# Routed-expert graph layer with batch norm, then biased multi-head attention over graphs

A Trainium2 kernel in raw Bass, and a series of changes to it. Each change is traced through the code, then its result is given.

The first block routes each graph to one of the experts, multiplies it by that expert's weights on PE, and sums values and squares per expert for a batch norm. Its last steps fold those sums into `bn`, spread them over all partitions with matmuls into banks of `ps`, and copy them to `tab` on ACT. The second block runs a software pipeline over quads of four graphs: batch norm and first layer, projections, scores with an adjacency bias, softmax, output and a second norm. Five engine programs run at once in each block. Explicit semaphores such as `spread`, `tab_set`, `rows_set` and `bn_applied` order their uses of SBUF and of the eight PSUM banks.

## The inputs

The reference program's inputs, by name, type and shape:

~~~text
x: float32 [128, 64, 512]
adj: float32 [128, 64, 64]
L0_gnn_router_w: float32 [512, 4]
L0_gnn_router_b: float32 [4]
L0_gnn_expert_w: float32 [4, 512, 512]
L0_gnn_bn_gamma: float32 [4, 512]
L0_gnn_bn_beta: float32 [4, 512]
L1_gnn_Wq: float32 [512, 512]
L1_gnn_Wk: float32 [512, 512]
L1_gnn_Wv: float32 [512, 512]
L1_gnn_Wo: float32 [512, 512]
~~~

## The kernel

This version passes the check below. Parts that the changes do not touch are left out, as marked.

~~~python
from contextlib import ExitStack
import numpy as np
import concourse.bass as bass
from concourse import mybir
from concourse.bass import ds
F32 = mybir.dt.float32
F32R = mybir.dt.float32r
I32 = mybir.dt.int32
ALU = mybir.AluOpType
ACT = mybir.ActivationFunctionType
AX = mybir.AxisListType
P = 128
RING1 = 4
RINGZ = 4
EPS = 1e-5
class Quad:
    def __init__(self, k, i=None, unroll=1):
        self.k, self.i, self.unroll = k, i, unroll
    def __add__(self, n):
        return Quad(self.k + n, self.i, self.unroll)
    def value(self, per_quad, extra=0):
        if self.i is None:
            return per_quad * self.k + extra
        return self.i * (per_quad * self.unroll) + (per_quad * self.k + extra)
# ... lines 25 to 28 left out
    def slot(self, n):
        return self.k % n
    def half(self):
        return Quad(self.k // 2, self.i, self.unroll // 2)
    def before(self, n):
        return self.i is None and self.k < n
def steps(eng, body, first, loop_from, loop_to, last, unroll):
    for s in range(first, loop_from):
        body(Quad(s))
    assert (loop_to - loop_from) % unroll == 0
    if loop_to > loop_from:
        with eng.Fori(0, (loop_to - loop_from) // unroll) as i:
            for u in range(unroll):
                body(Quad(loop_from + u, i, unroll))
    for s in range(loop_to, last + 1):
        body(Quad(s))
def graph_layers(nc, x, adj, adjT, router_w, router_b, expert_w, gammaT, betaT, wqT, wkT, wvT, woT, out):
    B, N, D = x.shape
    E = expert_w.shape[0]
    H = 16
    HD = D // H
    C = D // P
    HC = P // HD
    NQ = B // 4
    SLOTS = B + E
    TILES = SLOTS // 2
    YG = C * N
    BIG = max(B + 1, P + 1) * YG
    SCALE = float(D) ** -0.5
# ... lines 58 to 62 left out
    z_dram = nc.dram_tensor("z_scratch", [B + SLOTS, N, D], F32, kind="Internal").ap()
    z_q = z_dram[0:B].rearrange("(q t g) n d -> q (g n) t d", t=2, g=2)
    outer = ExitStack()
    with outer:
        def sem(name):
            return outer.enter_context(nc.semaphore(name))
        ps = outer.enter_context(nc.psum_tensor("ps", [P, 8, 512], F32))
        def sb(stack, name, shape, dt=F32):
            return stack.enter_context(nc.sbuf_tensor(name, shape, dt))
# ... lines 72 to 95 left out
        def load_zx(sp, q):
            row = ds(q.value(1), 1)
            sp.dma_start(zx[:, 0, :, :], z_q[row].rearrange("a p t d -> (a p) t d")).then_inc(zx_loaded, 16)
            sp.dma_start(zx[:, 1, :, :], x_q[row].rearrange("a p t d -> (a p) t d")).then_inc(zx_loaded, 16)
        with ExitStack() as st:
            x_in = [big[:, (NQ - RING1 + m) * 4 * YG:(NQ - RING1 + m + 1) * 4 * YG].rearrange("p (t d) -> p t d", t=2)
# ... lines 102 to 130 left out
            before = early[0:B, at:at + B]
            slot_id = early[:, at + B:at + B + SLOTS]
            slot_of = early[0:B, 0:SLOTS]
            same = early[0:B, SLOTS:SLOTS + B]
            empty = early[0:1, SLOTS + B:2 * SLOTS + B]
            tile_word = sb(st, "tile_word", [1, TILES], I32)
            place = sb(st, "place", [1, SLOTS], I32)
            tile_expert = sb(st, "tile_expert", [1, TILES], I32)
            inv_count = sb(st, "inv_count", [P, 2, E])
            bn = sb(st, "bn", [P, 4, C, E])
            psY = [ps[:, 2 * m:2 * m + 2, :].rearrange("p b (c n) -> p (b c) n", c=2) for m in range(4)]
            psZ = [ps[:, t, :] for t in range(2)]
            psT1 = [ps[:, 2 + k, :].rearrange("p (c e r) -> p c e r", c=C, e=E) for k in range(2)]
            psTab = [ps[:, bank, :] for bank in (4, 5, 6, 7, 0, 1)]
            psRow = ps[:, 2, :]
            psSmall = ps[:, 3, :]
            psSum = ps[:, 4:8, :]
            w_loaded = [sem(f"w_loaded{p}") for p in range(2)]
            w_high = sem("w_high")
            w_low = sem("w_low")
            small_loaded = sem("small_loaded")
            x_loaded = [sem(f"x_loaded{m}") for m in range(RING1)]
            adj_loaded1 = [sem(f"adj_loaded1_{m}") for m in range(RING1 // 2)]
# ... lines 154 to 184 left out
            NJ = TILES // 2
            w_rows = expert_w.rearrange("e (c p) d -> (e c) p d", p=P)
            wh_c, wl_c = (w.rearrange("p e c d -> p (e c) d") for w in (w_h, w_l))
            NW = E * C
            PIECES = min(NW, NQ // 2)
            assert NQ % 4 == 0
            def graph_cols(q, t):
                return big[:, ds(q.value(4 * YG, 2 * t * YG), 2 * YG)].rearrange("p (g c n) -> p c g n", g=2, c=C)
            def keep_y(eng, op, q, t):
                eng.wait_ge(y_done, q.value(2, t + 1))
                src = psY[2 * q.slot(2) + t]
                op(xsum[:, :, ds(q.value(4, 2 * t), 2)], src[:, :, P:P + 2]).then_inc(y_kept[t], 1)
                op(graph_cols(q, t), src[:, :, 0:P].rearrange("p c (g n) -> p c g n", g=2)).then_inc(y_kept[t], 1)
            def act_copy(dst, src):
                return nc.scalar.activation(dst, src, ACT.Copy)
            def with_pieces(keep, split):
                def step(q):
                    keep(q)
                    if q.slot(2) == 1 and (q.i is not None or q.k // 2 < NW):
                        split(q.half())
                return step
            def row(tensor, reg):
                return tensor[:, ds(reg, 1), :].rearrange("p a d -> p (a d)")
            def expert_of(eng, j, t):
                return eng.value_load(tile_expert[0:1, ds(j.value(2, t), 1)], min_val=0, max_val=E - 1)
            def z_slot(j, t):
                return 2 * j.slot(2) + t
            def y_half(g):
                return big[:, ds(g * YG, YG)].rearrange("p (c n) -> p c n", c=C)
            def word_of(eng, j, t):
                return eng.value_load(tile_word[0:1, ds(j.value(2, t), 1)], min_val=0, max_val=B * 257 + (E - 1) * 65536)
            def graphs_in(word):
                return [nc.s_assert_within(g % 256, 0, B, skip_runtime_bounds_check_because="a graph's number or B was packed")
                        for g in (word, word // 256)]
            with nc.Block() as block:
                @block.sync
                def _(sp):
                    def load_x(q):
                        p = q.slot(RING1)
                        sp.dma_start(x_in[p], x_q[ds(q.value(1), 1)].rearrange("a p t d -> (a p) t d")).then_inc(x_loaded[p], 16)
                    def load_adj(q):
                        p = q.slot(RING1)
# ... lines 227 to 243 left out
                    sp.dma_start(rw[:], router_w.rearrange("(c p) e -> p c e", p=P)).then_inc(small_loaded, 16)
                    sp.dma_start(rb[:], router_b.rearrange("(a e) -> a e", a=1).to_broadcast([B, E])).then_inc(small_loaded, 16)
                    sp.dma_start(gT[:], gammaT.rearrange("(c p) e -> p c e", p=P)).then_inc(small_loaded, 16)
                    sp.dma_start(bT[:], betaT.rearrange("(c p) e -> p c e", p=P)).then_inc(small_loaded, 16)
                    def step(q):
                        sp.wait_ge(y_done, q.value(2, 2))
                        load_x(q + RING1)
                        if q.slot(2) == 1:
                            load_adj(q + (RING1 - 1))
                            load_weights(q.half() + 2)
# ... lines 254 to 275 left out
                def _(pool):
                    nc.gpsimd.memset(ident[:], 0.0).then_inc(ids, 1)
                    nc.gpsimd.memset(before, 0.0).then_inc(ids, 1)
                    nc.gpsimd.iota(slot_id_i[:], pattern=[[1, SLOTS]], base=0, channel_multiplier=0).then_inc(ids, 1)
                    nc.gpsimd.iota(graph_id_i[:], pattern=[[0, 1]], base=-B, channel_multiplier=1).then_inc(ids, 1)
                    pool.wait_ge(ids, 4)
                    nc.gpsimd.affine_select(out=ident[:], in_=ident[:], compare_op=ALU.not_equal, fill=1.0,
                                            base=0, pattern=[[-1, P]], channel_multiplier=1).then_inc(ids, 1)
                    nc.gpsimd.affine_select(out=before, in_=before, compare_op=ALU.is_ge, fill=1.0,
                                            base=0, pattern=[[1, B]], channel_multiplier=-1).then_inc(ids, 1)
                    nc.gpsimd.memset(minus_half[:], -0.5).then_inc(ids, 1)
                    pool.wait_ge(w_low, NW)
                    nc.gpsimd.memset(z_sums[:], 0.0).then_inc(z_sums_zeroed, 1)
                    pool.wait_ge(sorted_, 4)
                    pool.wait_ge(z_sums_zeroed, 1)
                    def add_z(j):
                        for t in range(2):
                            e = expert_of(pool, j, t)
                            pool.wait_ge(z_copied, j.value(2, t + 1))
                            if not (j.before(1) and t == 0):
                                pool.wait_ge(z_summed, j.value(2, t))
                            sums = row(z_sums, e)
                            nc.gpsimd.tensor_tensor(sums, sums, zs[:, z_slot(j, t), :], ALU.add).then_inc(z_summed, 1)
                    steps(pool, add_z, 0, 3, NJ, NJ - 1, 2)
                    pool.wait_ge(yl_done, 4 * NJ)
                    pool.wait_ge(yh_done, 4 * NJ)
                    nc.gpsimd.memset(kz[0], 0.0).then_inc(zeroed, 1)
                    pool.wait_ge(bn_step, 3)
                    pool.wait_ge(ids, 7)
                    nc.gpsimd.tensor_tensor(bn[:, 1, :, :], bn[:, 1, :, :],
                                            minus_half[:].rearrange("p (c e) -> p c e", c=C), ALU.pow).then_inc(bn_root, 1)
                    for zeros in (kz[1], *vz):
                        nc.gpsimd.memset(zeros, 0.0).then_inc(zeroed, 1)
                    pool.wait_ge(zeroed, 4)
                @block.scalar
                def _(act):
                    def keep(q):
                        keep_y(act, act_copy, q, 0)
                    def high_part(n):
                        act.wait_ge(w_loaded[n.slot(2)], n.turn(2, 16, 16))
                        act_copy(row(wh_c, n.value(1)), raw[:, n.slot(2), :]).then_inc(w_high, 1)
                    steps(act, with_pieces(keep, high_part), 0, 0, NQ, NQ - 1, 4)
                    for n in range(PIECES, NW):
                        high_part(Quad(n))
                    act.wait_ge(sorted_, 4)
                    act.wait_ge(y_kept[0], 2 * NQ)
                    act.wait_ge(y_kept[1], 2 * NQ)
                    def y_high(j, t):
                        g = graphs_in(word_of(act, j, t))
                        if not j.before(1):
                            act.wait_ge(z_done, j.value(2, t - 1))
                        for h in range(2):
                            act_copy(yh[:, t, :, h * N:(h + 1) * N], y_half(g[h])).then_inc(yh_done, 1)
                    def z_out(j, t):
                        act.wait_ge(z_done, j.value(2, t + 1))
                        if not j.before(2):
                            act.wait_ge(z_stored[z_slot(j, t)], j.turn(2, 32))
                            act.wait_ge(z_summed, j.value(2, t - 3))
                        act_copy(zs[:, z_slot(j, t), :], psZ[t]).then_inc(z_copied, 1)
                        act.wait_ge(z_copied, j.value(2, t + 1))
                        if not (j.before(1) and t == 0):
                            act.wait_ge(squares_summed, j.value(2, t))
                        nc.scalar.activation(square[:], zs[:, z_slot(j, t), :], ACT.Square).then_inc(z_squared, 1)
                    def step(j):
                        for t in range(2):
                            y_high(j, t)
                            if not j.before(1):
                                z_out(j + -1, t)
                    steps(act, step, 0, 3, NJ, NJ - 1, 2)
                    for t in range(2):
                        z_out(Quad(NJ - 1), t)
                    act.wait_ge(squares_summed, TILES)
                    act_copy(square_sums[:, 0:2, :], psSum[:, 0:2, :]).then_inc(sums_set, 1)
                    def proj_high_part(m):
                        act.wait_ge(raw2_loaded[m], 16)
                        act_copy(w_h[:, m, :, :], raw2[:, m, :, :]).then_inc(proj_high, 1)
                    act.wait_ge(z_done, TILES)
                    act.wait_ge(rows_done, 1)
                    act_copy(rows[:, 0, :], ps[:, 0, :]).then_inc(rows_set, 1)
                    for m in range(4):
                        proj_high_part(m)
                    for k in range(2):
                        for e in range(E):
                            act.wait_ge(spread, k * E + e + 1)
                            act_copy(tab[:, k, e, :], psTab[(k * E + e) % 6]).then_inc(tab_set, 1)
                @block.vector
                def _(dve):
                    nc.vector.memset(aT, 0.0).then_inc(consts1, 1)
                    dve.wait_ge(consts1, 1)
                    for g in range(2):
                        ins = nc.vector.memset(aT[g * N:(g + 1) * N, :, :, P + g:P + g + 1], 1.0)
                    ins.then_inc(aT_ready, 1)
                    nc.vector.memset(ones[:], 1.0)
                    for e in range(E):
# ... lines 370 to 381 left out
                    def link(ins):
                        chain[0] += 1
                        ins.then_inc(route, 1)
                        dve.wait_ge(route, chain[0])
# ... lines 386 to 406 left out
                    link(nc.vector.scalar_tensor_tensor(out=same, in0=psRow[0:B, 0:B], scalar=ecol[:, 1:2], in1=before,
                                                        op0=ALU.is_equal, op1=ALU.mult))
                    link(nc.vector.tensor_reduce(rank[:, 0:1], same, AX.X, ALU.add))
                    link(nc.vector.tensor_scalar(even_i[:], psRow[0:B, B:B + E], 1.0, None, ALU.add))
                    link(nc.vector.tensor_scalar(even_i[:], even_i[:], 1, 1, ALU.logical_shift_right, ALU.logical_shift_left))
                    link(nc.vector.tensor_copy(even[:], even_i[:]))
                    link(nc.vector.scalar_tensor_tensor(out=even[:], in0=eid[0:B, 0, :], scalar=ecol[:, 0:1], in1=even[:],
                                                        op0=ALU.is_lt, op1=ALU.mult))
                    link(nc.vector.tensor_reduce(rank[:, 1:2], even[:], AX.X, ALU.add))
                    link(nc.vector.tensor_tensor(rank[:, 2:3], rank[:, 0:1], rank[:, 1:2], ALU.add))
                    link(nc.vector.tensor_scalar(slot_of, slot_id[0:B, :], rank[:, 2:3], None, ALU.is_equal))
                    link(nc.vector.tensor_scalar(inv_count[:, 0, :], psRow[:, B:B + E], float(N), 1.0, ALU.mult, ALU.max))
                    link(nc.vector.reciprocal(inv_count[:, 1, :], inv_count[:, 0, :]))
                    nc.vector.memset(psSum[:, 2:4, :], 0.0).then_inc(square_sums_zeroed, 1)
                    dve.wait_ge(route_pe, 2)
                    nc.vector.tensor_scalar(tile_word[:], psSmall[0:1, SLOTS + TILES:SLOTS + 2 * TILES], float(B * 257), None,
                                            ALU.add).then_inc(sorted_, 1)
                    link(nc.vector.tensor_scalar(empty, slot_id[0:1, :], float(B), None, ALU.add))
                    link(nc.vector.scalar_tensor_tensor(out=empty, in0=psSmall[0:1, 0:SLOTS], scalar=0.0, in1=empty,
                                                        op0=ALU.is_equal, op1=ALU.mult))
                    nc.vector.scalar_tensor_tensor(out=place[:], in0=psSmall[0:1, 0:SLOTS], scalar=float(B), in1=empty,
                                                   op0=ALU.add, op1=ALU.max).then_inc(sorted_, 1)
                    nc.vector.tensor_copy(tile_expert[:], psSmall[0:1, SLOTS:SLOTS + TILES]).then_inc(sorted_, 1)
                    dve.wait_ge(sorted_, 4)
                    dve.wait_ge(square_sums_zeroed, 2)
                    def y_low(j, t):
                        word = word_of(dve, j, t)
                        g = graphs_in(word)
                        for h in range(2):
                            dve.wait_ge(yh_done, j.value(4, 2 * t + h + 1))
                            half = slice(h * N, (h + 1) * N)
                            nc.vector.tensor_tensor(yl[:, t, :, half], y_half(g[h]), yh[:, t, :, half], ALU.subtract).then_inc(yl_done, 1)
                        return word // 65536
                    def add_squares(j, t, e):
# ... lines 441 to 445 left out
                    def step(j):
                        for t in range(2):
                            e = y_low(j, t)
                            if not j.before(1):
                                add_squares(j + -1, t, e)
# ... lines 451 to 455 left out
                    at = [0]
                    def bn_link(ins):
                        at[0] += 1
                        ins.then_inc(bn_step, 1)
                        dve.wait_ge(bn_step, at[0])
                    def low_part(m):
                        dve.wait_ge(proj_high, m + 1)
                        nc.vector.tensor_tensor(w_l[:, m, :, :], raw2[:, m, :, :], w_h[:, m, :, :], ALU.subtract).then_inc(proj_low, 1)
                    dve.wait_ge(rows_done, 2)
                    nc.vector.tensor_copy(rows[:, 1, :], ps[:, 1, :]).then_inc(rows_set, 1)
                    dve.wait_ge(folded, 1)
                    by_expert = inv_count[:, 1, :].unsqueeze(1).to_broadcast([P, C, E])
                    nc.vector.tensor_tensor(bn[:, 0, :, :], psT1[0][:, :, :, 0], by_expert, ALU.mult)
                    bn_link(nc.vector.tensor_tensor(bn[:, 1, :, :], psT1[1][:, :, :, 0], by_expert, ALU.mult))
                    bn_link(nc.vector.tensor_tensor(bn[:, 2, :, :], bn[:, 0, :, :], bn[:, 0, :, :], ALU.mult))
                    flat = [bn[:, i, :, :].rearrange("p c e -> p (c e)") for i in range(4)]
                    bn_link(nc.vector.scalar_tensor_tensor(out=flat[1], in0=flat[1], scalar=EPS, in1=flat[2],
                                                           op0=ALU.add, op1=ALU.subtract))
                    low_part(0)
                    dve.wait_ge(bn_root, 1)
                    bn_link(nc.vector.tensor_tensor(bn[:, 2, :, :], bn[:, 1, :, :], gT[:], ALU.mult))
                    bn_link(nc.vector.tensor_tensor(bn[:, 0, :, :], bn[:, 0, :, :], bn[:, 2, :, :], ALU.mult))
                    bn_link(nc.vector.tensor_tensor(bn[:, 3, :, :], bT[:], bn[:, 0, :, :], ALU.subtract))
                    for m in range(1, 4):
                        low_part(m)
                @block.tensor
                def _(pe):
# ... lines 483 to 506 left out
                    pe.matmul(psRow[:, B:B + E], ones[0:B, :].to_broadcast([B, P]), onehot[:], start=True, stop=True,
                              skip_group_check=True).then_inc(route_pe, 1)
                    pe.wait_ge(route, 14)
                    pe.matmul(psSmall[0:1, 0:SLOTS], graph_id[0:B, 0:1], slot_of, start=True, stop=True, skip_group_check=True)
# ... lines 511 to 517 left out
                    pe.matmul(psSmall[0:1, words + 2:words + TILES], ecol[:, 2:3], slot_of[:, 0:SLOTS - 4:2],
                              start=False, stop=True, skip_group_check=True).then_inc(route_pe, 1)
                    pe.wait_ge(sorted_, 4)
                    pe.wait_ge(w_low, NW)
# ... lines 522 to 533 left out
                    def step(j):
                        products(j, 0)
                        products(j, 1)
                    steps(pe, step, 0, 1, NJ, NJ - 1, 4)
                    pe.wait_ge(z_copied, TILES)
                    for k, sums in enumerate((z_sums, square_sums)):
                        if k == 0:
                            pe.wait_ge(z_summed, TILES)
                        else:
                            pe.wait_ge(sums_set, 2)
                        for e in range(E):
                            part_e = slice(e * (P // E), (e + 1) * (P // E))
                            ins = pe.matmul(ps[part_e, k, :], ones[:].to_broadcast([P, P // E]), sums[:, e, :],
                                            start=True, stop=True, skip_group_check=True)
                        ins.then_inc(rows_done, 1)
                    pe.wait_ge(rows_set, 2)
                    for c in range(C):
                        for k in range(2):
                            ins = pe.transpose(psT1[k][:, c, :, :].rearrange("p e r -> p (e r)"), rows[:, k, c * P:(c + 1) * P],
                                               ident[:])
                    ins.then_inc(folded, 1)
                    for k in range(2):
                        pe.wait_ge(bn_step, 4 if k == 0 else 6)
                        for e in range(E):
                            n = k * E + e
                            if n >= 6:
                                pe.wait_ge(tab_set, n - 5)
                            for c in range(C):
                                ins = pe.matmul(psTab[n % 6][:, c * P:(c + 1) * P], bn[:, 2 + k, c, e:e + 1].to_broadcast([P, P]),
                                                ident[:], start=True, stop=True, skip_group_check=True)
                            ins.then_inc(spread, 1)
        with ExitStack() as st:
            x1 = part(4, 2, D)
            qT = [part(C, 2 * P) for p in range(2)]
            sc = part(2, H, N)
            pT = part(H // 2, P)
            o = part(2, D)
            res = part(2, D)
# ... lines 572 to 586 left out
            RING_XT, RING_Q, RING_K, RING_V, RING_OT, RING_O = (1, 2), (3, 4, 5, 6), (7, 8, 9, 10), (11, 13), (12, 15), (14, 0)
            def ring(use):
                return ps[:, use % 4, :]
# ... lines 590 to 603 left out
            o_done = sem("o_done")
            xTh_done = sem("xTh_done")
            q_set = sem("q_set")
            k_set = sem("k_set")
            v_set = sem("v_set")
            exp_done = sem("exp_done")
            pT_set = sem("pT_set")
            oTh_done = sem("oTh_done")
            bn_applied = sem("bn_applied")
            bn_first = [sem(f"bn_first{n}") for n in range(2)]
            root1 = sem("root1")
            root2 = sem("root2")
            shifted = sem("shifted")
            relu_res = sem("relu_res")
            stats1 = sem("stats1")
            aggr1 = sem("aggr1")
            var1 = sem("var1")
            x1_done = sem("x1_done")
            xTl_done = sem("xTl_done")
# ... lines 623 to 629 left out
            o_normed = sem("o_normed")
            oTl_done = sem("oTl_done")
            res_done = sem("res_done")
            stats2 = sem("stats2")
            aggr2 = sem("aggr2")
            var2 = sem("var2")
            out_done = sem("out_done")
            def experts(eng, q, t):
                return [eng.value_load(expert[0:1, ds(q.value(4, 2 * t + g), 1)], min_val=0, max_val=E - 1) for g in range(2)]
            def first_batch_norm(eng, ops, graphs, steps_done):
                todo = [(k, *graph) for graph in graphs for k in range(2)]
                for n, (k, t, g, e) in enumerate(todo):
                    if n:
                        eng.wait_ge(steps_done, n)
                    half = slice(g * N, (g + 1) * N)
                    zt = zx[half, 0, t, :]
                    ins = ops.tensor_tensor(zt, zt, tab[half, k, ds(e, 1), :].rearrange("p a d -> p (a d)"),
                                            (ALU.mult, ALU.add)[k])
                    ins.then_inc(*((steps_done, 1) if n + 1 < len(todo) else (bn_applied, len(todo))))
            def pipeline(eng, body, loop_to=NQ - 1):
                def step(s):
                    body(*(s + n if s.i is not None or 0 <= s.k + n < NQ else None for n in (1, 0, -1, -2)))
                steps(eng, step, -1, 3, loop_to, NQ + 1, 4)
            with nc.Block() as block:
                @block.sync
                def _(sp):
                    def store(q, t):
                        sp.wait_ge(out_done, q.value(2, t + 1))
                        sp.dma_start(out_q[ds(q.value(1), 1), t].rearrange("a p d -> (a p) d"), res[:, t, :]
                                     ).then_inc(out_stored[t], 16)
                    def body(a, b, c, d):
                        if b is not None:
                            if not b.before(1):
                                sp.wait_ge(adj2_done, b.value(1))
                            sp.dma_start(adj_in, adj_q[ds(b.value(1), 1)].rearrange("a p t m -> (a p) t m")
                                         ).then_inc(adj_loaded, 16)
                        if d is not None:
                            store(d, 1)
                        if a is not None and (a.i is not None or a.k + 1 < NQ):
                            sp.wait_ge(relu_res, a.value(2, 2))
                            load_zx(sp, a + 1)
                        if c is not None:
                            store(c, 0)
                    pipeline(sp, body, NQ - 5)
                    for t in range(2):
                        sp.wait_ge(out_stored[t], 16 * NQ)
                @block.gpsimd
                def _(pool):
                    def shift(q, t):
                        if q.i is not None or q.k + 2 < NQ:
                            pool.wait_ge(bn_applied, (q + 2).value(8, 4 * t + 4))
                        pool.wait_ge(max_done, q.value(2, t + 1))
                        pool.wait_ge(absmax_done, q.value(2, t + 1))
                        nc.gpsimd.tensor_tensor(sc[:, t, :, :], sc[:, t, :, :],
                                                mx[:, t, :].unsqueeze(2).to_broadcast([P, H, N]),
                                                ALU.subtract).then_inc(shifted, 1)
                    def batch_norm(q, t):
                        e = experts(pool, q, t)
                        pool.wait_ge(zx_loaded, q.value(32, 32))
                        if q.before(1):
                            first_batch_norm(pool, nc.gpsimd, [(0, g, e[g]) for g in range(2)], bn_first[0])
                            return
                        if t == 1 and not q.before(2):
                            pool.wait_ge(shifted, (q + -2).value(2, 1))
                        for k, op in enumerate((ALU.mult, ALU.add)):
                            for g in range(2):
                                rows = slice(g * N, (g + 1) * N)
                                zt = zx[rows, 0, t, :]
                                if k or g:
                                    pool.wait_ge(bn_applied, q.value(8, 4 * t + 2 * k + g))
                                nc.gpsimd.tensor_tensor(zt, zt, tab[rows, k, ds(e[g], 1), :].rearrange("p a d -> p (a d)"),
                                                        op).then_inc(bn_applied, 1)
                    def root(q, t):
                        pool.wait_ge(var2, q.value(2, t + 1))
                        nc.gpsimd.tensor_tensor(rs2[:, t:t + 1], ve2[:, t:t + 1], minus_half[:, 0:1], ALU.pow).then_inc(root2, 1)
                    def body(a, b, c, d):
                        if a is not None:
                            if not a.before(3):
                                pool.wait_ge(root2, (a + -3).value(2, 1))
                            if not a.before(1):
                                pool.wait_ge(root1, a.value(1))
                            batch_norm(a, 0)
                        if c is not None:
                            shift(c, 0)
                        if a is not None and not a.before(1):
                            batch_norm(a, 1)
                        if d is not None:
                            if a is not None:
                                pool.wait_ge(bn_applied, a.value(8, 8))
                            root(d, 1)
                        if c is not None:
                            shift(c, 1)
                        if a is not None:
                            pool.wait_ge(var1, a.value(1, 1))
                            nc.gpsimd.tensor_tensor(rs1, ve1, minus_half[:, 0:2], ALU.pow).then_inc(root1, 1)
                        if c is not None:
                            root(c, 0)
                    pipeline(pool, body)
# ... lines 728 to 757 left out
                    def exponential(c, t):
                        act.wait_ge(shifted, c.value(2, t + 1))
                        nc.scalar.activation(sc[:, t, :, :], sc[:, t, :, :], ACT.Exp).then_inc(exp_done, 1)
# ... lines 761 to 771 left out
                    def body(a, b, c, d):
                        if b is not None:
                            transposed(b, 0)
                            transposed(b, 1)
                        if c is not None:
                            exponential(c, 0)
                        if b is not None:
                            for c_ in range(C):
                                q_out(b, c_)
                            k_out(b, 0)
                            k_out(b, 1)
                        if c is not None:
                            probs_out(c, 0)
                            exponential(c, 1)
                        if b is not None:
                            k_out(b, 2)
                            k_out(b, 3)
                            v_out(b, 0)
                        if c is not None:
                            probs_out(c, 1)
                            o_transposed(c, 0)
                        if b is not None:
                            v_out(b, 1)
                        if c is not None:
                            o_transposed(c, 1)
                    pipeline(act, body)
                @block.vector
                def _(dve):
                    nc.vector.memset(waiter, 0.0).then_inc(zeros2, 1)
                    dve.wait_ge(zeros2, 1)
                    def first_layer(a):
                        slot = a.slot(4)
                        for t in range(2):
                            dve.wait_ge(bn_applied, a.value(8, 8 if a.before(1) else 4 * t + 4))
                            if not a.before(4):
                                dve.wait_ge(res_done, a.value(2, t - 7))
                            nc.vector.scalar_tensor_tensor(out=x1[:, slot, t, :], in0=zx[:, 0, t, :], scalar=0.0,
                                                           in1=zx[:, 1, t, :], op0=ALU.max, op1=ALU.add).then_inc(relu_res, 1)
                            dve.wait_ge(relu_res, a.value(2, t + 1))
                            nc.vector.bn_stats(st1[:, t, :], x1[:, slot, t, :]).then_inc(stats1, 1)
# ... lines 812 to 827 left out
                    def double_adj(c):
                        dve.wait_ge(adj_loaded, c.value(16, 16))
                        if not c.before(1):
                            dve.wait_ge(biased, c.value(2))
                        nc.vector.tensor_tensor(adj2, adj_in, adj_in, ALU.add).then_inc(adj2_done, 1)
                    def add_bias(c, t):
# ... lines 834 to 839 left out
                        nc.vector.scalar_tensor_tensor(out=sc[:, t, :, :], in0=psS.rearrange("p (h m) -> p h m", m=N), scalar=SCALE,
                                                       in1=adj2[:, t, :].unsqueeze(1).to_broadcast([P, H, N]),
                                                       op0=ALU.mult, op1=ALU.add).then_inc(biased, 1)
                    def maxima(c, t):
                        dve.wait_ge(biased, c.value(2, t + 1))
# ... lines 845 to 848 left out
                        nc.vector.tensor_reduce(amx[:, t, :], sc[:, t, :, :], AX.X, ALU.max,
                                                apply_absolute_value=True).then_inc(absmax_done, 1)
                    def totals(c, t):
                        dve.wait_ge(exp_done, c.value(2, t + 1))
# ... lines 853 to 860 left out
                        nc.vector.scalar_tensor_tensor(out=inv[:, t, :], in0=amx[:, t, :], scalar=0.0, in1=inv[:, t, :],
                                                       op0=ALU.is_gt, op1=ALU.mult).then_inc(inv_done, 1)
                    def normalise(c, t):
                        dve.wait_ge(pv_done, c.value(2, t + 1))
# ... lines 865 to 867 left out
                        for g in range(2):
                            rows = slice(g * N, (g + 1) * N)
                            nc.vector.tensor_tensor(
                                o[rows, t, :].rearrange("p (k j d) -> p k j d", j=2, d=HD),
                                psO[rows, :, g, :].rearrange("p k (j d) -> p k j d", d=HD),
                                inv[rows, t, :].rearrange("p (k j) -> p k j", j=2).unsqueeze(3).to_broadcast([N, H // 2, 2, HD]),
                                ALU.mult).then_inc(o_normed, 1)
                    def o_transposed_low(c, t):
                        dve.wait_ge(oTh_done, c.value(2, t + 1))
# ... lines 877 to 887 left out
                        nc.vector.bn_aggr(ag2[:, t, :], st2[:, t, :]).then_inc(aggr2, 1)
                        dve.wait_ge(aggr2, c.value(2, t + 1))
                        nc.vector.tensor_scalar(ve2[:, t:t + 1], ag2[:, t, 1:2], EPS, None, ALU.add).then_inc(var2, 1)
                    def second_norm(c, t):
                        dve.wait_ge(root2, c.value(2, t + 1))
                        nc.vector.tensor_scalar(res[:, t, :], res[:, t, :], ag2[:, t, 0:1], rs2[:, t:t + 1],
                                                ALU.subtract, ALU.mult).then_inc(out_done, 1)
                    e = experts(dve, Quad(0), 1)
                    dve.wait_ge(zx_loaded, 32)
                    first_batch_norm(dve, nc.vector, [(1, g, e[g]) for g in range(2)], bn_first[1])
                    def body(a, b, c, d):
                        if c is not None:
                            double_adj(c)
                            add_bias(c, 0)
                        if b is not None:
                            transposed_low(b, 0)
                            transposed_low(b, 1)
                        if c is not None:
                            maxima(c, 0)
                        if d is not None:
                            second_residual(d, 1)
                        if c is not None:
                            add_bias(c, 1)
                            maxima(c, 1)
                            totals(c, 0)
                        if d is not None:
                            second_norm(d, 1)
                        if a is not None:
                            first_layer(a)
                        if c is not None:
                            normalise(c, 0)
                            totals(c, 1)
                        if a is not None:
                            first_norm(a)
                        if c is not None:
                            o_transposed_low(c, 0)
                            normalise(c, 1)
                            second_residual(c, 0)
                            o_transposed_low(c, 1)
                            second_norm(c, 0)
                    pipeline(dve, body)
                @block.tensor
                def _(pe):
# ... lines 931 to 970 left out
                    def values(b, t):
                        pe.wait_ge(k_set, b.value(C, 1 if t == 0 else 3))
                        cols = slice(t * P, (t + 1) * P)
                        split_product(ring(RING_V[t]), lambda i: xTh[:, i, cols], lambda i: xTl[:, i, cols],
                                      lambda i: w_h[:, 2, i, :], lambda i: w_l[:, 2, i, :]).then_inc(v_done, 1)
# ... lines 976 to 1004 left out
                    def body(a, b, c, d):
                        if c is not None:
                            scores(c, 0)
                        if b is not None:
                            transposes(b, 0)
                            transposes(b, 1)
                        if d is not None:
                            output(d, 1, (oTl_done, d.value(2, 1)))
                        if c is not None:
                            scores(c, 1)
                        if b is not None:
                            pe.wait_ge(xTl_done, b.value(2, 2))
                            if not b.before(2):
                                free = ((oTl_done, b.value(2, -2)), (res_done, b.value(2, -2)))
                            elif not b.before(1):
                                free = ((v_set, 1), (k_set, 2))
                            else:
                                free = ((xTl_done, 1), (xTl_done, 1))
                            free += ((xTl_done, b.value(2, 1)), (xTl_done, b.value(2, 2)))
                            for c_ in range(C):
                                project(b, 0, c_, RING_Q, q_done, *free[c_])
                            for c_ in range(2):
                                project(b, 1, c_, RING_K, k_done, q_set, b.value(C, c_ + 1))
                        if c is not None:
                            prob_transposes(c, 0)
                        if b is not None:
                            for c_ in range(2, C):
                                project(b, 1, c_, RING_K, k_done, q_set, b.value(C, c_ + 1))
                        if c is not None:
                            attend(c, 0)
                        if b is not None:
                            values(b, 0)
                        if c is not None:
                            prob_transposes(c, 1)
                            o_transposes(c, 0, (k_set, b.value(C, 2)) if b is not None else (res_done, c.value(2)))
                        if b is not None:
                            values(b, 1)
                        if c is not None:
                            attend(c, 1)
                            output(c, 0, (k_set, b.value(C, 4)) if b is not None else (res_done, c.value(2, -1)))
                            o_transposes(c, 1, (v_set, b.value(2, 1)) if b is not None else (oTl_done, c.value(2)))
                    pipeline(pe, body)
_IN = ["x", "adj", "adjT", "router_w", "router_b", "expert_w", "gammaT", "betaT", "wqT", "wkT", "wvT", "woT"]
def kernel(x, adj, L0_gnn_router_w, L0_gnn_router_b, L0_gnn_expert_w, L0_gnn_bn_gamma, L0_gnn_bn_beta,
# ... lines 1049 to 1059 left out
    for name in _IN:
        a = np.ascontiguousarray(laid_out[name])
        arrays[f"in_{name}"] = a
        args.append(nc.dram_tensor(f"in_{name}", a.shape, mybir.dt.from_np(a.dtype), kind="ExternalInput").ap())
    args.append(nc.dram_tensor("out_0", x.shape, F32, kind="ExternalOutput").ap())
# ... lines 1065 to 1068 left out
~~~

## The check

Each version is built for the chip and then run in the instruction-level simulator with its race detector on. The run must end, and the outputs must be finite and agree with the reference within bounds. A version can fail by a data race (a PSUM bank conflict among them), a semaphore race, a deadlock, NaN or inf, wrong values, a read of memory that it has not written, or a refusal by the build. The simulator fills memory that was never written with NaN and refuses most reads of bytes that still belong to an earlier tile.

## Change 1, to the kernel above

~~~diff
--- before.py
+++ after.py
@@ -357,7 +357,7 @@
                     for k in range(2):
                         for e in range(E):
                             act.wait_ge(spread, k * E + e + 1)
-                            act_copy(tab[:, k, e, :], psTab[(k * E + e) % 6]).then_inc(tab_set, 1)
+                            act_copy(tab[:, k, e, :], ps[:, 4 + (k * E + e) % 4, :]).then_inc(tab_set, 1)
                 @block.vector
                 def _(dve):
                     nc.vector.memset(aT, 0.0).then_inc(consts1, 1)
~~~

The change makes the Activation copies into `tab` read bank `4 + (k * E + e) % 4` of `ps` in place of `psTab[(k * E + e) % 6]`. Two things are to be checked: whether the bank each `act_copy` reads is the one the matmuls counted by that `spread` value wrote, and whether the `tab_set` wait before a bank is rewritten covers every copy that reads that bank.

With E = 4, one bank of `psSum` per expert, there are eight tables, n = 0 to 7. PE writes table n through `psTab[n % 6]`, and `psTab` lists banks 4, 5, 6, 7, 0, 1. The copies now read bank `4 + n % 4`. For n = 0 to 3 the two agree. Table 4 is written to bank 0, but its copy, released by `spread` at 5, reads bank 4.

PE writes table 6 into `psTab[0]`, which is bank 4 again. Its `pe.wait_ge(tab_set, n - 5)` asks for 1, so only the copy of table 0 must have finished. Once `spread` is at 5, nothing makes table 6 wait for the copy of table 4, nor that copy for table 6. ACT can read bank 4 on all 128 partitions while PE writes it, which the Trainium skill's PSUM page describes as a hardware collision, reads included.

The copies of tables 4 to 7 also fetch other tables' values. Values are compared only after the run ends, while the race is met at the access.

Verdict: it fails with a data race.

Result: the version failed with a data race.

~~~text
PsumBankConflict: PSUM bank conflict (core 0): Activation READ(ps) and the earlier PE WRITE(ps) both use PSUM bank 4, partitions 0-31, and nothing orders them: the earlier instruction is PE instruction #1103 and engine Activation is only synchronized with PE instructions through #1095. Two engines may not access one 2048-byte PSUM bank within the same 32-partition quadrant at the same time, reads included and whether or not their bytes overlap (here partitions 0-127 on PE and 0-127 on Activation): the bank is one single-ported RAM per partition and the hardware does not arbitrate. On trn2 the NEFF runs to completion and NRT reports TRAINIUM_NC_ERROR_TYPE_PSUM_COLLISION (NRT_EXEC_COMPLETED_WITH_ERR, code 1004), a colliding read can return corrupted data and a colliding Activation or DVE write is mostly dropped; measured for every pairing of a PE write, an Activation read or write and a DVE read or write in one block, clean across quadrants and across banks. Order the two with a semaphore wait, or put them on different banks. (neuron-cc's scheduler fences such pairs, in a pass concourse does not run; Tile serializes the accesses to each PSUM bank.)
[cut]
~~~

## Change 2, to the kernel above

This one passes the check and is taken as given; a later change starts from it.

~~~diff
--- before.py
+++ after.py
@@ -299,12 +299,13 @@
                     steps(pool, add_z, 0, 3, NJ, NJ - 1, 2)
                     pool.wait_ge(yl_done, 4 * NJ)
                     pool.wait_ge(yh_done, 4 * NJ)
-                    nc.gpsimd.memset(kz[0], 0.0).then_inc(zeroed, 1)
+                    for zeros in kz:
+                        nc.gpsimd.memset(zeros, 0.0).then_inc(zeroed, 1)
                     pool.wait_ge(bn_step, 3)
                     pool.wait_ge(ids, 7)
                     nc.gpsimd.tensor_tensor(bn[:, 1, :, :], bn[:, 1, :, :],
                                             minus_half[:].rearrange("p (c e) -> p c e", c=C), ALU.pow).then_inc(bn_root, 1)
-                    for zeros in (kz[1], *vz):
+                    for zeros in vz:
                         nc.gpsimd.memset(zeros, 0.0).then_inc(zeroed, 1)
                     pool.wait_ge(zeroed, 4)
                 @block.scalar
~~~

## Change 3, on top of change 2

~~~diff
--- before.py
+++ after.py
@@ -141,7 +141,6 @@
             psY = [ps[:, 2 * m:2 * m + 2, :].rearrange("p b (c n) -> p (b c) n", c=2) for m in range(4)]
             psZ = [ps[:, t, :] for t in range(2)]
             psT1 = [ps[:, 2 + k, :].rearrange("p (c e r) -> p c e r", c=C, e=E) for k in range(2)]
-            psTab = [ps[:, bank, :] for bank in (4, 5, 6, 7, 0, 1)]
             psRow = ps[:, 2, :]
             psSmall = ps[:, 3, :]
             psSum = ps[:, 4:8, :]
@@ -358,7 +357,7 @@
                     for k in range(2):
                         for e in range(E):
                             act.wait_ge(spread, k * E + e + 1)
-                            act_copy(tab[:, k, e, :], psTab[(k * E + e) % 6]).then_inc(tab_set, 1)
+                            act_copy(tab[:, k, e, :], ps[:, 4 + (k * E + e) % 4, :]).then_inc(tab_set, 1)
                 @block.vector
                 def _(dve):
                     nc.vector.memset(aT, 0.0).then_inc(consts1, 1)
@@ -557,10 +556,10 @@
                         pe.wait_ge(bn_step, 4 if k == 0 else 6)
                         for e in range(E):
                             n = k * E + e
-                            if n >= 6:
-                                pe.wait_ge(tab_set, n - 5)
+                            if n >= 4:
+                                pe.wait_ge(tab_set, n - 3)
                             for c in range(C):
-                                ins = pe.matmul(psTab[n % 6][:, c * P:(c + 1) * P], bn[:, 2 + k, c, e:e + 1].to_broadcast([P, P]),
+                                ins = pe.matmul(ps[:, 4 + n % 4, c * P:(c + 1) * P], bn[:, 2 + k, c, e:e + 1].to_broadcast([P, P]),
                                                 ident[:], start=True, stop=True, skip_group_check=True)
                             ins.then_inc(spread, 1)
         with ExitStack() as st:
~~~

The change drops `psTab` and rotates the table matmuls and their copies over banks 4 to 7 of `ps`, with a `tab_set` wait from the fifth table on. Two things are to be checked: whether `tab_set` at `n - 3` means the copy of table `n - 4` has left its bank, and whether all users of `psSum` are finished before the first table matmul writes there.

ACT's copy of table n waits for `spread` at n + 1 and reads bank `4 + n % 4`, the bank PE wrote. Copies run in the order of n on a strict FIFO queue, each adding 1 to `tab_set`. `pe.wait_ge(tab_set, n - 3)` thus asks for the copies of tables 0 to n - 4: 1 at n = 4, 4 at n = 7. Table n - 4 is the previous tenant of the bank. That copy needs only `spread` at n - 3, already given, so the wait cannot deadlock.

`psSum` is banks 4 to 7. ACT copies `psSum[:, 0:2, :]` after `act.wait_ge(squares_summed, TILES)`, giving one of the two counts in `pe.wait_ge(sums_set, 2)`. PE passes that wait before it reads all four rows of `square_sums`, and the table matmuls stand later in its program. Tables 0 to 3 keep banks 4, 5, 6, 7 and their `bn_step` wait, so each bank's first write is the same instruction. Matmuls complete in program order, so tables 4 to 7 land after those.

Verdict: it passes the check.

Result: the version passed the check.

## Change 4, on top of change 3

~~~diff
--- before.py
+++ after.py
@@ -137,10 +137,10 @@
             place = sb(st, "place", [1, SLOTS], I32)
             tile_expert = sb(st, "tile_expert", [1, TILES], I32)
             inv_count = sb(st, "inv_count", [P, 2, E])
+            fold = sb(st, "fold", [P, E])
             bn = sb(st, "bn", [P, 4, C, E])
             psY = [ps[:, 2 * m:2 * m + 2, :].rearrange("p b (c n) -> p (b c) n", c=2) for m in range(4)]
             psZ = [ps[:, t, :] for t in range(2)]
-            psT1 = [ps[:, 2 + k, :].rearrange("p (c e r) -> p c e r", c=C, e=E) for k in range(2)]
             psRow = ps[:, 2, :]
             psSmall = ps[:, 3, :]
             psSum = ps[:, 4:8, :]
@@ -417,6 +417,7 @@
                     link(nc.vector.tensor_scalar(slot_of, slot_id[0:B, :], rank[:, 2:3], None, ALU.is_equal))
                     link(nc.vector.tensor_scalar(inv_count[:, 0, :], psRow[:, B:B + E], float(N), 1.0, ALU.mult, ALU.max))
                     link(nc.vector.reciprocal(inv_count[:, 1, :], inv_count[:, 0, :]))
+                    nc.vector.tensor_tensor(fold[:], ident[:, 0:P:P // E], inv_count[:, 1, :], ALU.mult)
                     nc.vector.memset(psSum[:, 2:4, :], 0.0).then_inc(square_sums_zeroed, 1)
                     dve.wait_ge(route_pe, 2)
                     nc.vector.tensor_scalar(tile_word[:], psSmall[0:1, SLOTS + TILES:SLOTS + 2 * TILES], float(B * 257), None,
@@ -464,9 +465,8 @@
                     dve.wait_ge(rows_done, 2)
                     nc.vector.tensor_copy(rows[:, 1, :], ps[:, 1, :]).then_inc(rows_set, 1)
                     dve.wait_ge(folded, 1)
-                    by_expert = inv_count[:, 1, :].unsqueeze(1).to_broadcast([P, C, E])
-                    nc.vector.tensor_tensor(bn[:, 0, :, :], psT1[0][:, :, :, 0], by_expert, ALU.mult)
-                    bn_link(nc.vector.tensor_tensor(bn[:, 1, :, :], psT1[1][:, :, :, 0], by_expert, ALU.mult))
+                    psF = psSmall[:, 0:C * 2 * E].rearrange("p (c k e) -> p k c e", k=2, e=E)
+                    bn_link(nc.vector.tensor_copy(bn[:, 0:2, :, :], psF))
                     bn_link(nc.vector.tensor_tensor(bn[:, 2, :, :], bn[:, 0, :, :], bn[:, 0, :, :], ALU.mult))
                     flat = [bn[:, i, :, :].rearrange("p c e -> p (c e)") for i in range(4)]
                     bn_link(nc.vector.scalar_tensor_tensor(out=flat[1], in0=flat[1], scalar=EPS, in1=flat[2],
@@ -549,8 +549,9 @@
                     pe.wait_ge(rows_set, 2)
                     for c in range(C):
                         for k in range(2):
-                            ins = pe.transpose(psT1[k][:, c, :, :].rearrange("p e r -> p (e r)"), rows[:, k, c * P:(c + 1) * P],
-                                               ident[:])
+                            n = (c * 2 + k) * E
+                            ins = pe.matmul(psSmall[:, n:n + E], rows[:, k, c * P:(c + 1) * P], fold[:],
+                                            start=True, stop=True, skip_group_check=True)
                     ins.then_inc(folded, 1)
                     for k in range(2):
                         pe.wait_ge(bn_step, 4 if k == 0 else 6)
@@ -636,16 +637,17 @@
             out_done = sem("out_done")
             def experts(eng, q, t):
                 return [eng.value_load(expert[0:1, ds(q.value(4, 2 * t + g), 1)], min_val=0, max_val=E - 1) for g in range(2)]
-            def first_batch_norm(eng, ops, graphs, steps_done):
-                todo = [(k, *graph) for graph in graphs for k in range(2)]
-                for n, (k, t, g, e) in enumerate(todo):
+            def first_batch_norm(eng, ops, t, e):
+                for n, (k, g) in enumerate(((0, 0), (0, 1), (1, 0), (1, 1))):
                     if n:
-                        eng.wait_ge(steps_done, n)
-                    half = slice(g * N, (g + 1) * N)
-                    zt = zx[half, 0, t, :]
-                    ins = ops.tensor_tensor(zt, zt, tab[half, k, ds(e, 1), :].rearrange("p a d -> p (a d)"),
+                        eng.wait_ge(bn_first[t], n)
+                    part_g = slice(g * N, (g + 1) * N)
+                    zt = zx[part_g, 0, t, :]
+                    ins = ops.tensor_tensor(zt, zt, tab[part_g, k, ds(e[g], 1), :].rearrange("p a d -> p (a d)"),
                                             (ALU.mult, ALU.add)[k])
-                    ins.then_inc(*((steps_done, 1) if n + 1 < len(todo) else (bn_applied, len(todo))))
+                    if n < 3:
+                        ins.then_inc(bn_first[t], 1)
+                ins.then_inc(bn_applied, 4)
             def pipeline(eng, body, loop_to=NQ - 1):
                 def step(s):
                     body(*(s + n if s.i is not None or 0 <= s.k + n < NQ else None for n in (1, 0, -1, -2)))
@@ -687,7 +689,7 @@
                         e = experts(pool, q, t)
                         pool.wait_ge(zx_loaded, q.value(32, 32))
                         if q.before(1):
-                            first_batch_norm(pool, nc.gpsimd, [(0, g, e[g]) for g in range(2)], bn_first[0])
+                            first_batch_norm(pool, nc.gpsimd, t, e)
                             return
                         if t == 1 and not q.before(2):
                             pool.wait_ge(shifted, (q + -2).value(2, 1))
@@ -894,7 +896,7 @@
                                                 ALU.subtract, ALU.mult).then_inc(out_done, 1)
                     e = experts(dve, Quad(0), 1)
                     dve.wait_ge(zx_loaded, 32)
-                    first_batch_norm(dve, nc.vector, [(1, g, e[g]) for g in range(2)], bn_first[1])
+                    first_batch_norm(dve, nc.vector, 1, e)
                     def body(a, b, c, d):
                         if c is not None:
                             double_adj(c)
~~~

The change removes `psT1`, folds `rows` by matmuls with a new scaled selector `fold` into `psSmall`, copies the result to `bn`, and reorders the steps of `first_batch_norm`. Two things are to be checked: whether DVE's write of `fold`, which carries no increment, is ordered before the matmuls that read it, and whether all earlier reads of `psSmall` are finished when those matmuls overwrite its columns.

`fold` is written by a DVE instruction with no `then_inc`. Behind it in DVE's strict FIFO queue stand the `psSum` memset, the slot instructions, the `y_low` loop and the `rows[:, 1, :]` copy. That copy gives one `rows_set` count and ACT's `rows[:, 0, :]` copy the other. `pe.wait_ge(rows_set, 2)` stands ahead of the matmuls that read `fold`. The passing kernel already lets PE read `ones`, whose `memset` carries no count. The read of `ident` for `fold` is safe as well: Pool's select for `ident` counts on `ids` ahead of the one for `before`, which DVE already reads for `same`.

`psSmall` is bank 3. DVE reads it for `score`, `tile_word`, `empty`, `place` and `tile_expert`; `score` and `empty` are closed by `link` and the others count on `sorted_`. All precede the same `rows` copy, so `rows_set` at 2 puts them behind. The transposes into `psT1[1]`, also bank 3, wrote there behind the same wait. The eight matmuls fill columns 0 to 31, four each and none twice. `start=True` clears written bits, not data, so finished columns survive. Matmuls complete in program order, so `folded` on the last covers all 32 for `psF`. One `bn_link` replaces one, so `bn_step` counts hold. `first_batch_norm` now issues both multiplies first; its adds wait for `bn_first[t]` at 2 and 3, and the last add gives `bn_applied` 4 as before.

Verdict: it passes the check.

Result: the version passed the check.
